# A change to a kernel

A Trainium2 kernel in raw Bass. Each change is traced through the code before it is run; then its result is given, and at the end why.

## The inputs

From the reference program:

~~~python
kernel_name = 'mk_adaln_attn_ffn_d1_seqx_r8_04c0f9'
~~~

The reference program's inputs, by name, type and shape:

~~~text
x: float32 [8, 128, 128]
itok_B_0_63: int32 [8]
condB_zX: float32 [8]
condB_zY: float32 [8]
condB_zR: float32 [8]
L0_cond_W: float32 [64, 128, 128]
L0_cond_b: float32 [64, 128]
L0_attn_Wq: float32 [128, 128]
L0_attn_bq: float32 [128]
L0_attn_Wk: float32 [128, 128]
L0_attn_bk: float32 [128]
L0_attn_Wv: float32 [128, 128]
L0_attn_bv: float32 [128]
L0_attn_Wo: float32 [128, 128]
L0_attn_bo: float32 [128]
L0_attn_Wq_lsr: float32 [16, 8, 32]
L0_attn_Wk_lsr: float32 [16, 8, 32]
L0_ffn_Wg: float32 [128, 8]
L0_ffn_W1: float32 [8, 128, 256]
L0_ffn_W2: float32 [8, 128, 256]
L0_ffn_W3: float32 [8, 256, 128]
~~~

## The kernel

This version passes the check below. Parts that the changes do not touch are left out, as marked.

~~~python
import concourse.bass as bass
from concourse import mybir
from contextlib import ExitStack
def adaln_attention_reaction_moe(
    nc: bass.Bass,
    x: bass.AP,
    category: bass.AP,
    coef_x: bass.AP,
    coef_y: bass.AP,
    coef_r: bass.AP,
    cond_w: bass.AP,
    cond_b: bass.AP,
# ... lines 13 to 27 left out
):
# ... lines 29 to 36 left out
    B, T, D = x.shape
    CATS = cond_w.shape[0]
    H, DH, RANK = wq_lsr.shape
    E, _, HID = w1.shape
    PAIRS = B // 2
    HALF = B // 2
    QR = 4
# ... lines 44 to 49 stand in the diff
    ctx = ExitStack()
    with ctx:
        def sb(name, shape, dt=F32):
            return ctx.enter_context(nc.sbuf_tensor(name, shape, dt))
        def pb(name):
# ... lines 55 to 60 stand in the diff
        proj_w = sb("proj_w", [128, 3, D])
        wk_nat = sb("wk_nat", [128, D])
        lsr_nat = sb("lsr_nat", [128, 2, RANK])
        cols_in = sb("cols_in", [128, 3])
        bo_rows = sb("bo_rows", [T, D])
        cat_row = sb("cat_row", [1, B], I32)
        cat_i = sb("cat_i", [CATS, B], I32)
        coef_rows = sb("coef_rows", [T, 3, B])
        w_gate_sb = sb("w_gate_sb", [D, E])
# ... lines 70 to 72 left out
        ident_b = sb("ident_b", [128, 128], BF16)
        causal_b = sb("causal_b", [T, QC, T], BF16)
        head_rows = sb("head_rows", [128, H])
# ... lines 76 to 82 left out
        fold = sb("fold", [128, 128])
        wkT = sb("wkT", [D, 128])
        bk_fold = sb("bk_fold", [128, 1])
        cat_f = sb("cat_f", [CATS, B])
        onehot = sb("onehot", [CATS, B])
        cond_bias = sb("cond_bias", [D, B])
# ... lines 89 to 101 stand in the diff
        probs = sb("probs", [T, 2, QC, T])
        row_sum = sb("row_sum", [T, 2, QC, QR])
        inv_sum = sb("inv_sum", [T, 2 * H])
        probsT = sb("probsT", [T, 2, QC, T])
# ... lines 106 to 124 left out
        pick = sb("pick", [T, 2, 2, E])
        gates = sb("gates", [T, 2, E])
        tanh_u = sb("tanh_u", [128, 2, 2 * T])
        silu_u = sb("silu_u", [128, 2, 2 * T])
# ... lines 129 to 134 stand in the diff
        ps_y = [pb("ps_y0"), pb("ps_y1")]
        ps_m = pb("ps_m")
        in_x = [sem("in_x0"), sem("in_x1")]
        in_cat = sem("in_cat")
# ... lines 139 to 144 stand in the diff
        in_rows = sem("in_rows")
        in_coef = sem("in_coef")
        in_gate = sem("in_gate")
# ... lines 148 to 151 left out
        c_heads = sem("c_heads")
# ... lines 153 to 161 left out
        wk_mm = sem("wk_mm")
# ... lines 163 to 173 left out
        hT_mm = sem("hT_mm")
        hT_cp = sem("hT_cp")
        q_mm = sem("q_mm")
        q_cp = sem("q_cp")
        k_mm = sem("k_mm")
# ... lines 179 to 187 stand in the diff
        pT_done = sem("pT_done")
        pT_cp = sem("pT_cp")
        av_done = sem("av_done")
        yraw_cp = sem("yraw_cp")
        inv_done = sem("inv_done")
# ... lines 193 to 207 left out
        duT_cp = sem("duT_cp")
# ... lines 209 to 211 left out
        top_done = sem("top_done")
# ... lines 213 to 224 left out
        acc_done = sem("acc_done")
        out_done = sem("out_done")
# ... lines 227 to 250 stand in the diff
            pool.memset(stencil[:, :], 0.0).then_inc(c_stencil, 1)
            pool.iota(part_i[:, :], pattern=[[0, 1]], base=0, channel_multiplier=1).then_inc(c_iota, 1)
            pool.iota(expert_i[:, :], pattern=[[1, E]], base=0, channel_multiplier=0).then_inc(c_iota, 1)
            pool.wait_ge(c_id, 1)
            pool.affine_select(out=ident[:, :], in_=ident[:, :], compare_op=ALU.not_equal, fill=1.0,
                               base=0, pattern=[[-1, 128]], channel_multiplier=1).then_inc(c_id, 1)
            pool.wait_ge(c_heads, 1)
            pool.affine_select(out=head_rows[:, :], in_=head_rows[:, :], compare_op=ALU.is_ge, fill=0.0,
                               base=0, pattern=[[-DH, H]], channel_multiplier=1).then_inc(c_heads, 1)
# ... lines 260 to 265 stand in the diff
            for n, (first, size, base, value) in enumerate(
                    [(0, T, 0, -2.0), (0, T, 1, 1.0), (0, T, -1, 1.0), (0, 1, -1, 2.0), (T - 1, 1, 2 - T, 2.0)]):
                pool.wait_ge(c_stencil, n + 1)
# ... lines 269 to 324 stand in the diff
                                                bias=neg_max[:, g % 2, c:c + 1],
                                                accum_out=row_sum[:, g // QR, c, g % QR:g % QR + 1])
                last.then_inc(exp_done, 1)
# ... lines 328 to 334 stand in the diff
            def copy_yT(p):
                act.wait_ge(yT_mm, p + 1)
                nc.scalar.activation(yT[:, :, :], ps_m[:, 0:2 * T].rearrange("h (b i) -> h b i", b=2), ACT.Identity,
                                     bias=cols_in[:, 2:3]).then_inc(yT_cp, 1)
            def reaction(p):
                act.wait_ge(x1_done, p + 1)
                act.wait_ge(coef_staged, p + 1)
                for b in range(2):
                    last = nc.scalar.activation(react[:, b, :], x1[:, b, 1:D + 1], ACT.Identity,
                                                scale=coef_p[:, 2, b:b + 1], bias=coef_p[:, 3, b:b + 1])
                last.then_inc(react_done, 1)
            def copy_duT(p):
                act.wait_ge(duT_mm, p + 1)
                nc.scalar.activation(duT[:, :, :], ps_m[:, 0:2 * T].rearrange("d (b s) -> d b s", b=2), ACT.Copy)\
                    .then_inc(duT_cp, 1)
            def tanh_slot(f, s):
                act.wait_ge(uv_done, SLOTS * f + s + 1)
                nc.scalar.activation(tanh_u[:, s % 2, :], ps_uv[s % 2][:, 0:2 * T], ACT.Tanh, scale=0.5)\
                    .then_inc(tanh_done, 1)
            def tanh_gap(f):
                act.wait_ge(gap_done, f + 1)
# ... lines 356 to 373 stand in the diff
                    act.wait_ge(in_w12[1], 16)
                nc.scalar.activation(w12_hi[:, :, 2 * q:2 * q + 2, :], w12_nat[:, :, 2 * q:2 * q + 2, :], ACT.Copy)\
                    .then_inc(hi_done, 1)
            act.wait_ge(lsr_tr, 1)
            nc.scalar.activation(lsrT[:, :, :], ps_s[1][0:RANK, 0:256].rearrange("r (i h) -> r i h", i=2), ACT.Copy)\
                .then_inc(lsr_cp, 1)
# ... lines 380 to 413 stand in the diff
                    tanh_gap(PAIRS - 1)
        @block.vector
        def _(dve):
            def row_max(p, g):
# ... lines 418 to 434 stand in the diff
            def invert_sums(p):
                dve.wait_ge(exp_done, GROUPS * (p + 1))
                nc.vector.reciprocal(inv_sum[:, :], row_sum[:, :, :, :].rearrange("i b c r -> i (b c r)"))\
                    .then_inc(inv_done, 1)
            def norm_y(p):
                dve.wait_ge(ytr_done, p + 1)
                dve.wait_ge(inv_done, p + 1)
                nc.vector.tensor_tensor(
                    y_nat[:, :, :].rearrange("i b (h d) -> i (b h) d", h=H),
                    ps_m[:, 0:2 * D].rearrange("i (n d) -> i n d", d=DH),
                    inv_sum[:, :].rearrange("i (n a) -> i n a", a=1).to_broadcast([T, 2 * H, DH]),
                    ALU.mult).then_inc(ynorm_done, 1)
            def first_residual(p):
                dve.wait_ge(o_done, p + 1)
# ... lines 449 to 455 stand in the diff
                dve.wait_ge(x1_done, p + 1)
                nc.vector.tensor_copy(x1[:, :, 0:D + 2:D + 1], x1[:, :, 2:D:D - 3]).then_inc(x1_edges, 1)
            def diffuse(p):
# ... lines 459 to 463 left out
                for b in range(2):
                    nc.vector.scalar_tensor_tensor(du_part[:, b, :], side_sum[:, b, :], coef_p[:, 0, b:b + 1],
                                                   react_x[:, b, :], ALU.mult, ALU.add).then_inc(dup_done, 1)
                dve.wait_ge(lap_done, p + 1)
                for b in range(2):
                    dve.wait_ge(dup_done, 2 * p + b + 1)
                    last = nc.vector.scalar_tensor_tensor(du[:, b, :], ps_m[:, D * b:D * b + D],
                                                          coef_p[:, 1, b:b + 1], du_part[:, b, :],
# ... lines 472 to 478 stand in the diff
                nc.vector.tensor_copy(duT_hi[:, :], flat).then_inc(duh_cp, 1)
                dve.wait_ge(duh_cp, p + 1)
                nc.vector.tensor_tensor(duT_lo[:, :], flat, duT_hi[:, :].bitcast(F32), ALU.subtract)\
                    .then_inc(dul_cp, 1)
            def rank_experts(f):
# ... lines 484 to 487 left out
                last.then_inc(top_done, 1)
                dve.wait_ge(top_done, f + 1)
                nc.vector.tensor_tensor(gap[:, :].rearrange("t (b a) -> t b a", a=1), top8[:, :, 0:1],
                                        top8[:, :, 1:2], ALU.subtract).then_inc(gap_done, 1)
# ... lines 492 to 496 left out
            def weigh_experts(f):
                dve.wait_ge(gap_tanh, f + 1)
                for k, sign in enumerate((0.25, -0.25)):
                    nc.vector.tensor_scalar(gate2[:, :, k:k + 1], gap_t[:, :].rearrange("t (b a) -> t b a", a=1),
                                            sign, 0.25, ALU.mult, ALU.add).then_inc(gate2_done, 1)
                dve.wait_ge(index_f, f + 1)
                dve.wait_ge(gate2_done, 2 * f + 2)
                for b in range(2):
                    for k in range(2):
                        nc.vector.tensor_scalar(pick[:, k, b, :], expert_f[:, :], top_f[:, b, k:k + 1],
                                                gate2[:, b, k:k + 1], ALU.is_equal, ALU.mult).then_inc(picked, 1)
# ... lines 508 to 510 left out
            def silu(f, s):
                dve.wait_ge(tanh_done, SLOTS * f + s + 1)
                nc.vector.scalar_tensor_tensor(silu_u[:, s % 2, :], tanh_u[:, s % 2, :], 1.0,
                                               ps_uv[s % 2][:, 0:2 * T], ALU.add, ALU.mult).then_inc(silu_done, 1)
            def gate_hidden(f, s):
                dve.wait_ge(silu_done, SLOTS * f + s + 1)
                nc.vector.tensor_tensor(hidden[:, s % 2, :, :].rearrange("h b t -> h (b t)"), silu_u[:, s % 2, :],
                                        ps_uv[s % 2][:, 2 * T:4 * T], ALU.mult).then_inc(hid_done, 1)
            def add_expert(f, e):
                dve.wait_ge(y_done, SLOTS * f + 2 * e + 2)
# ... lines 521 to 532 left out
            def bias_h(half):
                dve.wait_ge(hT_mm, half + 1)
                part = slice(HALF * half, HALF * half + HALF)
                nc.vector.tensor_tensor(hT[:, part, :], ps_uv[1][:, :].rearrange("d (b t) -> d b t", b=HALF),
                                        cond_bias[:, part].rearrange("d (b a) -> d b a", a=1)
                                        .to_broadcast([D, HALF, T]), ALU.add).then_inc(hT_cp, 1)
            def bias_k(half):
                dve.wait_ge(k_mm, half + 1)
                nc.vector.tensor_scalar(qk_all[:, 2 * half:2 * half + 2, 1, :],
                                        ps_y[1][:, :].rearrange("h (p t) -> h p t", p=2), bk_fold[:, 0:1], None,
                                        ALU.add).then_inc(k_cp, 1)
            def w1_rest(q):
                dve.wait_ge(hi_done, q + 1)
                nc.vector.tensor_tensor(w12_lo[:, 0, 2 * q:2 * q + 2, :], w12_nat[:, 0, 2 * q:2 * q + 2, :],
                                        w12_hi[:, 0, 2 * q:2 * q + 2, :].bitcast(F32), ALU.subtract)\
                    .then_inc(lo_done, 1)
            nc.vector.memset(v_pad[:, :, :], 0.0).then_inc(c_zero, 1)
            nc.vector.memset(result[:, :, :], 0.0).then_inc(out_done, 1)
            dve.wait_ge(c_id, 2)
            nc.vector.tensor_copy(ident_b[:, :], ident[:, :]).then_inc(c_id, 1)
            dve.wait_ge(in_cond_b, 32)
            dve.wait_ge(c_iota, 2)
            nc.vector.tensor_copy(cat_f[:, :], cat_i[:, :]).then_inc(cast_done, 1)
# ... lines 556 to 564 left out
            dve.wait_ge(c_heads, 3)
# ... lines 566 to 570 left out
            nc.vector.tensor_copy(cond_bias[:, :], ps_y[0][:, 0:B]).then_inc(cb_cp, 1)
            dve.wait_ge(cb_cp, 1)
            bias_h(0)
            dve.wait_ge(wk_mm, 1)
            nc.vector.tensor_copy(wkT[:, :], ps_y[1][:, 0:128]).then_inc(wk_cp, 1)
# ... lines 576 to 586 stand in the diff
            nc.vector.tensor_copy(coef[:, :, 0, :], rows(0)).then_inc(coef_done, 1)
            nc.vector.tensor_copy(coef[:, :, 1, :], rows(1)).then_inc(coef_done, 1)
# ... lines 589 to 619 stand in the diff
                    if s == 1:
                        weigh_experts(f)
# ... lines 622 to 641 stand in the diff
                if s == 0:
                    rank_experts(PAIRS - 1)
                if s == 1:
                    weigh_experts(PAIRS - 1)
# ... lines 646 to 649 left out
        def _(pe):
            mm = nc.tensor.matmul
            def transpose_x(half):
                pe.wait_ge(in_x[half], 16)
                if half:
                    pe.wait_ge(v_cp, half)
                for b in range(HALF):
                    last = nc.tensor.transpose(ps_uv[0][:, T * b:T * b + T], x_nat[:, HALF * half + b, :], ident[:, :])
                last.then_inc(xT_mm, 1)
            def condition(half):
                pe.wait_ge(xT_cp, half + 1)
                if half:
                    pe.wait_ge(hT_cp, half)
# ... lines 663 to 669 stand in the diff
                if half:
                    pe.wait_ge(q_cp, half)
                mm(ps_y[0][:, :], proj_wT[:, 0, :], hT[:, HALF * half:HALF * half + HALF, :],
                   start=True, stop=True).then_inc(q_mm, 1)
            def project_k(half):
                if half:
                    pe.wait_ge(k_cp, half)
                mm(ps_y[1][:, :], wkT[:, :], hT[:, HALF * half:HALF * half + HALF, :],
                   start=True, stop=True).then_inc(k_mm, 1)
            def project_v(half):
                pe.wait_ge(xT_cp, half + 1)
                for b in range(HALF):
                    last = mm(ps_uv[0][:, D * b:D * b + D], hT[:, HALF * half + b, :], proj_wT[:, 1, :],
                              start=True, stop=True)
                last.then_inc(v_mm, 1)
# ... lines 685 to 700 stand in the diff
                last.then_inc(pT_done, 1)
            def weigh_values(p, g):
                b, r = g // QR, g % QR
# ... lines 704 to 713 stand in the diff
                last.then_inc(av_done, 1)
            def transpose_y(p):
                pe.wait_ge(yraw_cp, 2 * p + 2)
# ... lines 717 to 719 left out
            def transpose_y_back(p):
                pe.wait_ge(ynorm_done, p + 1)
                for b in range(2):
                    last = nc.tensor.transpose(ps_m[:, T * b:T * b + T], y_nat[:, b, :], ident[:, :])
                last.then_inc(yT_mm, 1)
            def project_out(p):
                pe.wait_ge(yT_cp, p + 1)
                for b in range(2):
                    last = mm(ps_m[:, D * b:D * b + D], yT[:, b, :], proj_wT[:, 2, :], start=True, stop=True)
                last.then_inc(o_done, 1)
            def laplace_tokens(p):
                pe.wait_ge(x1_done, p + 1)
                mm(ps_m[:, 0:2 * D], stencil[:, :], x1[:, :, 1:D + 1], start=True, stop=True).then_inc(lap_done, 1)
            def transpose_du(p):
                pe.wait_ge(du_done, p + 1)
# ... lines 735 to 742 stand in the diff
            def expert_up(f, s):
# ... lines 744 to 746 left out
                if s >= 2:
                    pe.wait_ge(hid_done, SLOTS * f + s - 1)
# ... lines 749 to 756 left out
            def expert_down(f, s):
                e, c = s // 2, s % 2
                pe.wait_ge(hid_done, SLOTS * f + s + 1)
                if c == 0 and e >= 2:
                    pe.wait_ge(acc_done, E * f + e - 1)
                for b in range(2):
                    last = mm(ps_y[e % 2][:, D * b:D * b + D], hidden[:, s % 2, b, :], w3_sb[:, e, c, :],
# ... lines 764 to 770 stand in the diff
            pe.wait_ge(in_lsr, 32)
            for i in range(2):
                last = nc.tensor.transpose(ps_s[1][0:RANK, 128 * i:128 * i + 128], lsr_nat[:, i, :], ident[:, :])
# ... lines 774 to 776 left out
            mm(ps_t[:, 0:128], lsrT[:, 1, :], lsrT[:, 0, :], start=True, stop=True).then_inc(fold_mm, 1)
            pe.wait_ge(onehot_done, 1)
            mm(ps_y[0][:, 0:B], cond_b_sb[:, :], onehot[:, :], start=True, stop=True).then_inc(cb_mm, 1)
            condition(0)
            pe.wait_ge(fold_cp, 1)
# ... lines 782 to 788 stand in the diff
            pe.wait_ge(wk_cp, 2)
            project_k(0)
# ... lines 791 to 797 stand in the diff
                if 1 <= g <= GROUPS:
# ... lines 799 to 840 stand in the diff
                    expert_down(PAIRS - 1, s - 1)
            expert_down(PAIRS - 1, SLOTS - 1)
# ... lines 843 to 862 left out
~~~

## The check

Each version is built for the chip and then run in the instruction-level simulator with its race detector on. The run must end, and the outputs must be finite and agree with the reference within bounds. A version can fail by a data race, a semaphore race, a deadlock, NaN or inf, wrong values, a read of memory that it has not written, or a refusal by the build. The simulator fills memory that was never written with NaN and refuses most reads of bytes that still belong to an earlier tile.

## Change 1, to the kernel above

~~~diff
--- before.py
+++ after.py
@@ -44,6 +44,8 @@
     QC = H // QR
     SLOTS = 2 * E
     GROUPS = 2 * QR
+    PARTS = 3
+    STACK = PARTS * PARTS * DH
     SCALE = float(RANK) ** -0.5
     MASKED = -1e30
     assert D == T == H * DH == 128 and HID == 256 and B == 8 and QC == 4
@@ -55,6 +57,10 @@
             return ctx.enter_context(nc.psum_tensor(name, [128, 512], F32))
         def sem(name):
             return ctx.enter_context(nc.semaphore(name))
+        def stack_of(p, i, rows):
+            return stack[rows, i, :, :] if p == 1 else stack_kept[rows, i, max(0, p - 1), :, :]
+        def later(p):
+            return not isinstance(p, int) or p > 0
         x_nat = sb("x_nat", [T, B, D])
         cond_w_sb = sb("cond_w_sb", [D, B, D])
         cond_b_sb = sb("cond_b_sb", [CATS, D])
@@ -89,13 +95,15 @@
         w12_hi = sb("w12_hi", [D, 2, E, HID], F32R)
         w12_lo = sb("w12_lo", [D, 2, E, HID], F32R)
         coef = sb("coef", [T, PAIRS, 4, 2])
-        xT = sb("xT", [D, B, T])
+        xT = sb("xT", [D, HALF, T])
         hT = sb("hT", [D, B, T])
         qk_all = sb("qk_all", [128, PAIRS, 2, 2 * T])
+        qk_parts = sb("qk_parts", [128, PAIRS, PARTS, 2, 2 * T], BF16)
+        qk_rest = sb("qk_rest", [128, 2, 2 * T])
+        stack_kept = sb("stack_kept", [STACK, 2, PAIRS - 1, H, 2 * T], BF16)
         v_all = sb("v_all", [T, PAIRS, 2, D])
         xbo_all = sb("xbo_all", [T, PAIRS, 2, D])
-        qk = sb("qk", [128, 2, 2, T])
-        k_head = sb("k_head", [128, 2, QR, QC, T])
+        stack = sb("stack", [STACK, 2, H, 2 * T], BF16)
         v_pad = sb("v_pad", [T, 2 * QC, 160])
         coef_p = sb("coef_p", [T, 4, 2])
         neg_max = sb("neg_max", [T, 2, QC])
@@ -129,6 +137,8 @@
         hidden = sb("hidden", [128, 2, 2, T])
         acc = sb("acc", [T, 2, D])
         result = sb("result", [T, 2, D])
+        q_trip = nc.dram_tensor("q_trip", [PAIRS, PARTS, DH, H, 2 * T], BF16).ap()
+        k_trip = nc.dram_tensor("k_trip", [PAIRS, 2 * PARTS - 1, DH, H, 2 * T], BF16).ap()
         ps_uv = [pb("ps_uv0"), pb("ps_uv1")]
         ps_s = [pb("ps_s0"), pb("ps_s1")]
         ps_t = pb("ps_t")
@@ -139,6 +149,7 @@
         in_cond_w = [sem(f"in_cond_w{b}") for b in range(B)]
         in_cond_b = sem("in_cond_b")
         in_proj = sem("in_proj")
+        in_wo = sem("in_wo")
         in_wk = sem("in_wk")
         in_lsr = sem("in_lsr")
         in_cols = sem("in_cols")
@@ -179,9 +190,14 @@
         k_cp = sem("k_cp")
         v_mm = sem("v_mm")
         v_cp = sem("v_cp")
-        qk_staged = sem("qk_staged")
+        part_cp = [sem(f"part_cp{a}") for a in range(PARTS)]
+        rest_done = sem("rest_done")
+        q_out = [sem(f"q_out{p}") for p in range(PAIRS)]
+        k_out = [sem(f"k_out{p}") for p in range(PAIRS)]
+        q_in = [sem(f"q_in{p}") for p in range(PAIRS)]
+        k_in = [sem(f"k_in{p}") for p in range(PAIRS)]
+        stack_in = sem("stack_in")
         v_staged = sem("v_staged")
-        k_masked = sem("k_masked")
         s_done = sem("s_done")
         max_done = sem("max_done")
         exp_done = sem("exp_done")
@@ -227,24 +243,59 @@
         block = ctx.enter_context(nc.Block())
         @block.sync
         def _(sp):
+            def gather_weights(half):
+                for b in range(HALF * half, HALF * half + HALF):
+                    cat = sp.value_load(cat_row[0:1, b:b + 1], min_val=0, max_val=CATS - 1)
+                    sp.dma_start(cond_w_sb[:, b, :], cond_w[bass.ds(cat, 1), :, :].rearrange("a d h -> (a d) h"))\
+                      .then_inc(in_cond_w[b], 16)
+            def k_through_dram(p):
+                for a in range(PARTS):
+                    sp.wait_ge(part_cp[a], p + 1)
+                    for row in ([a, a + PARTS] if a < PARTS - 1 else [a]):
+                        sp.dma_start(k_trip[p, row].rearrange("d h t -> h d t"), qk_parts[:, p, a, 1, :])\
+                          .then_inc(k_out[p], 16)
+                sp.wait_ge(k_out[p], 16 * (2 * PARTS - 1))
+                for g in range(PARTS):
+                    rows = slice(PARTS * DH * g, PARTS * DH * (g + 1))
+                    sp.dma_start(stack_of(p, 1, rows),
+                                 k_trip[p, g:g + PARTS].rearrange("a d h t -> (a d) h t")).then_inc(k_in[p], 16)
+            def stage_stack(f):
+                for i in range(2):
+                    sp.dma_start(stack[:, i, :, :], stack_kept[:, i, bass.ds(f + 1, 1), :, :]
+                                 .rearrange("k p h t -> k (p h) t")).then_inc(stack_in, 16)
+            def store(f):
+                sp.wait_ge(acc_done, E * f + E)
+                sp.dma_start(out[bass.ds(2 * f, 2)].rearrange("b t d -> t b d"), result[:, :, :])\
+                  .then_inc(out_done, 16)
             sp.dma_start(cat_row[:, :], category.rearrange("(a b) -> a b", a=1)).then_inc(in_cat, 16)
             sp.dma_start(x_nat[:, 0:HALF, :], x[0:HALF].rearrange("b t d -> t b d")).then_inc(in_x[0], 16)
             sp.wait_ge(in_cat, 16)
-            for b in range(B):
-                cat = sp.value_load(cat_row[0:1, b:b + 1], min_val=0, max_val=CATS - 1)
-                sp.dma_start(cond_w_sb[:, b, :], cond_w[bass.ds(cat, 1), :, :].rearrange("a d h -> (a d) h"))\
-                  .then_inc(in_cond_w[b], 16)
+            gather_weights(0)
             sp.dma_start(x_nat[:, HALF:B, :], x[HALF:B].rearrange("b t d -> t b d")).then_inc(in_x[1], 16)
+            gather_weights(1)
+            k_through_dram(0)
             for i, w in enumerate((w1, w2)):
                 sp.dma_start(w12_nat[:, i, :, :], w.rearrange("e d h -> d e h")).then_inc(in_w12[i], 16)
             sp.dma_start(w3_sb[:, :, :, :], w3.rearrange("e (c h) d -> h e c d", c=2)).then_inc(in_w3, 16)
-            with sp.Fori(0, PAIRS) as f:
-                sp.wait_ge(acc_done, E * f + E)
-                sp.dma_start(out[bass.ds(2 * f, 2)].rearrange("b t d -> t b d"), result[:, :, :])\
-                  .then_inc(out_done, 16)
+            for p in range(1, PAIRS):
+                k_through_dram(p)
+            for p in range(2, PAIRS):
+                sp.wait_ge(k_in[p], 16 * PARTS)
+                sp.wait_ge(q_in[p], 16 * PARTS)
+            with sp.Fori(0, PAIRS - 2) as f:
+                sp.wait_ge(s_done, GROUPS * (f + 2))
+                stage_stack(f)
+                store(f)
+            store(PAIRS - 2)
+            store(PAIRS - 1)
             sp.wait_ge(out_done, 16 * PAIRS + 1)
         @block.gpsimd
         def _(pool):
+            pool.dma_start(cat_i[:, :], category.rearrange("(a b) -> a b", a=1).to_broadcast([CATS, B]))\
+                .then_inc(in_cond_b, 16)
+            pool.dma_start(cond_b_sb[:, :], cond_b).then_inc(in_cond_b, 16)
+            for i, v in enumerate((bk, bq, bv)):
+                pool.dma_start(cols_in[:, i:i + 1], v.rearrange("(p a) -> p a", a=1)).then_inc(in_cols, 16)
             pool.memset(ident[:, :], 0.0).then_inc(c_id, 1)
             pool.memset(causal_b[:, :, :], 0.0).then_inc(c_causal, 1)
             pool.memset(head_rows[:, :], 1.0).then_inc(c_heads, 1)
@@ -260,6 +311,12 @@
             pool.wait_ge(c_heads, 2)
             pool.affine_select(out=head_rows[:, :], in_=head_rows[:, :], compare_op=ALU.is_ge, fill=0.0,
                                base=DH - 1, pattern=[[DH, H]], channel_multiplier=-1).then_inc(c_heads, 1)
+            pool.dma_start(proj_w[:, 2, :], wo).then_inc(in_wo, 16)
+            pool.dma_start(bo_rows[:, :], bo.rearrange("(a d) -> a d", a=1).to_broadcast([T, D])).then_inc(in_rows, 16)
+            for i, v in enumerate((coef_x, coef_y, coef_r)):
+                pool.dma_start(coef_rows[:, i, :], v.rearrange("(a b) -> a b", a=1).to_broadcast([T, B]))\
+                    .then_inc(in_coef, 16)
+            pool.dma_start(w_gate_sb[:, :], w_gate).then_inc(in_gate, 16)
             pool.wait_ge(c_causal, 1)
             pool.affine_select(out=causal_b[:, :, :], in_=causal_b[:, :, :], compare_op=ALU.is_ge, fill=MASKED,
                                base=0, pattern=[[0, QC], [-1, T]], channel_multiplier=1).then_inc(c_causal, 1)
@@ -269,56 +326,47 @@
                 cells = stencil[:, first:first + size]
                 pool.affine_select(out=cells, in_=cells, compare_op=ALU.not_equal, fill=value,
                                    base=base, pattern=[[-1, size]], channel_multiplier=1).then_inc(c_stencil, 1)
-            def mask_keys(rows):
-                for r in rows:
-                    for c in range(QC):
-                        last = pool.tensor_scalar(k_head[:, :, r, c, :], qk[:, 1, :, :],
-                                                  head_rows[:, QR * c + r:QR * c + r + 1], 1.0, ALU.mult, ALU.mult)
-                    last.then_inc(k_masked, 1)
+            def q_through_dram(p):
+                for a in range(PARTS):
+                    pool.wait_ge(part_cp[a], p + 1)
+                    pool.dma_start(q_trip[p, a].rearrange("d h t -> h d t"), qk_parts[:, p, a, 0, :])\
+                        .then_inc(q_out[p], 16)
+                pool.wait_ge(q_out[p], 16 * PARTS)
+                for g in range(PARTS):
+                    rows = slice(PARTS * DH * g, PARTS * DH * (g + 1))
+                    pool.dma_start(stack_of(p, 0, rows),
+                                   q_trip[p].rearrange("a d h t -> (a d) h t")).then_inc(q_in[p], 16)
             def sides(p):
                 pool.wait_ge(x1_edges, p + 1)
                 pool.tensor_tensor(side_sum[:, :, :], x1[:, :, 0:D], x1[:, :, 2:D + 2], ALU.add)\
                     .then_inc(side_done, 1)
-            pool.wait_ge(c_heads, 3)
-            pool.wait_ge(qk_staged, 1)
-            mask_keys(range(QR))
+            q_through_dram(0)
             pool.wait_ge(in_rows, 16)
             for half in range(2):
                 pool.wait_ge(in_x[half], 16)
                 for b in range(HALF * half, HALF * half + HALF):
                     last = pool.tensor_tensor(xbo_all[:, b // 2, b % 2, :], x_nat[:, b, :], bo_rows[:, :], ALU.add)
                 last.then_inc(xbo_done, 1)
+            for p in range(1, PAIRS):
+                q_through_dram(p)
             for q in range(QC):
                 pool.wait_ge(hi_done, q + 1)
                 pool.tensor_tensor(w12_lo[:, 1, 2 * q:2 * q + 2, :], w12_nat[:, 1, 2 * q:2 * q + 2, :],
                                    w12_hi[:, 1, 2 * q:2 * q + 2, :].bitcast(F32), ALU.subtract).then_inc(lo_done, 1)
             sides(0)
-            pool.wait_ge(qk_staged, 2)
-            mask_keys(range(QR))
             with pool.Fori(0, PAIRS - 1) as f:
                 sides(f + 1)
-                mask_keys(range(QR))
         @block.scalar
         def _(act):
-            for i, w in enumerate((wq, wv, wo)):
-                act.dma_start(proj_w[:, i, :], w).then_inc(in_proj, 16)
             for i, w in enumerate((wq_lsr, wk_lsr)):
                 act.dma_start(lsr_nat[:, i, :], w.rearrange("h d r -> (h d) r")).then_inc(in_lsr, 16)
             act.dma_start(wk_nat[:, :], wk).then_inc(in_wk, 16)
-            act.dma_start(cat_i[:, :], category.rearrange("(a b) -> a b", a=1).to_broadcast([CATS, B]))\
-               .then_inc(in_cond_b, 16)
-            act.dma_start(cond_b_sb[:, :], cond_b).then_inc(in_cond_b, 16)
-            for i, v in enumerate((bq, bk, bv)):
-                act.dma_start(cols_in[:, i:i + 1], v.rearrange("(p a) -> p a", a=1)).then_inc(in_cols, 16)
-            act.dma_start(bo_rows[:, :], bo.rearrange("(a d) -> a d", a=1).to_broadcast([T, D])).then_inc(in_rows, 16)
-            for i, v in enumerate((coef_x, coef_y, coef_r)):
-                act.dma_start(coef_rows[:, i, :], v.rearrange("(a b) -> a b", a=1).to_broadcast([T, B]))\
-                   .then_inc(in_coef, 16)
-            act.dma_start(w_gate_sb[:, :], w_gate).then_inc(in_gate, 16)
+            for i, w in enumerate((wq, wv)):
+                act.dma_start(proj_w[:, i, :], w).then_inc(in_proj, 16)
             def exps(p, g):
                 G = GROUPS * p + g
                 act.wait_ge(max_done, G + 1)
-                if g >= 2 or not isinstance(p, int):
+                if g >= 2 or later(p):
                     act.wait_ge(pT_done, G - 1)
                 for c in range(QC):
                     last = nc.scalar.activation(probs[:, g % 2, c, :], ps_s[g % 2][:, T * c:T * c + T], ACT.Exp,
@@ -328,7 +376,7 @@
             def copy_probsT(p, g):
                 G = GROUPS * p + g
                 act.wait_ge(pT_done, G + 1)
-                if g >= 2 or not isinstance(p, int):
+                if g >= 2 or later(p):
                     act.wait_ge(av_done, G - 1)
                 nc.scalar.activation(probsT[:, g % 2, :, :], ps_t[:, :].rearrange("j (c i) -> j c i", c=QC), ACT.Copy)\
                     .then_inc(pT_cp, 1)
@@ -356,18 +404,24 @@
                 nc.scalar.activation(gap_t[:, :], gap[:, :], ACT.Tanh, scale=0.5).then_inc(gap_tanh, 1)
             def copy_xT(half):
                 act.wait_ge(xT_mm, half + 1)
-                nc.scalar.activation(xT[:, HALF * half:HALF * half + HALF, :],
+                if half:
+                    act.wait_ge(hT_mm, half)
+                nc.scalar.activation(xT[:, :, :],
                                      ps_uv[0][:, :].rearrange("d (b t) -> d b t", b=HALF), ACT.Copy).then_inc(xT_cp, 1)
             def copy_q(half):
                 act.wait_ge(q_mm, half + 1)
                 nc.scalar.activation(qk_all[:, 2 * half:2 * half + 2, 0, :],
                                      ps_y[0][:, :].rearrange("h (p t) -> h p t", p=2), ACT.Identity,
-                                     bias=cols_in[:, 0:1]).then_inc(q_cp, 1)
+                                     bias=cols_in[:, 1:2]).then_inc(q_cp, 1)
             def copy_v(half):
                 act.wait_ge(v_mm, half + 1)
                 nc.scalar.activation(v_all[:, 2 * half:2 * half + 2, :, :],
                                      ps_uv[0][:, :].rearrange("t (p b h) -> t p b h", p=2, b=2), ACT.Copy)\
                     .then_inc(v_cp, 1)
+            def first_part(p):
+                act.wait_ge(q_cp, p // 2 + 1)
+                act.wait_ge(k_cp, p // 2 + 1)
+                nc.scalar.activation(qk_parts[:, p, 0, :, :], qk_all[:, p, :, :], ACT.Copy).then_inc(part_cp[0], 1)
             def round_w12(q):
                 if q == 0:
                     act.wait_ge(in_w12[0], 16)
@@ -380,34 +434,51 @@
             copy_xT(0)
             act.wait_ge(in_cols, 48)
             copy_q(0)
+            first_part(0)
             copy_v(0)
-            fill = {0: [lambda: copy_xT(1)], 2: [lambda: copy_q(1)], 3: [lambda: copy_v(1), lambda: round_w12(0)],
-                    4: [lambda: round_w12(1)], 5: [lambda: round_w12(2)], 6: [lambda: round_w12(3)]}
-            for g in range(GROUPS + 1):
-                if g < GROUPS:
-                    exps(0, g)
-                if g >= 1:
-                    copy_probsT(0, g - 1)
-                for step in fill.get(g, []):
-                    step()
+            copy_xT(1)
+            first_part(1)
+            copy_q(1)
+            copy_v(1)
+            first_part(2)
+            first_part(3)
+            for g in range(GROUPS):
+                exps(0, g)
+                if g >= GROUPS - QC:
+                    round_w12(g - GROUPS + QC)
+            exps(1, 0)
             copy_yT(0)
+            exps(1, 1)
+            copy_probsT(1, 0)
             reaction(0)
             copy_duT(0)
-            with act.Fori(0, PAIRS - 1) as f:
+            copy_probsT(1, 1)
+            exps(1, 2)
+            copy_probsT(1, 2)
+            exps(1, 3)
+            copy_probsT(1, 3)
+            def body(f, ahead):
                 for s in range(SLOTS):
+                    if 2 <= s <= QR + 1:
+                        copy_probsT(f + 1, QR + s - 2)
+                    if ahead and s >= SLOTS - QR:
+                        copy_probsT(f + 2, s - SLOTS + QR)
                     tanh_slot(f, s)
-                    if s < GROUPS:
-                        exps(f + 1, s)
-                    if 1 <= s <= GROUPS:
-                        copy_probsT(f + 1, s - 1)
+                    if s < QR:
+                        exps(f + 1, QR + s)
+                    if ahead and 10 <= s < 10 + QR:
+                        exps(f + 2, s - 10)
                     if s == 0:
                         tanh_gap(f)
+                    if s == 7:
+                        copy_yT(f + 1)
+                    if s == 8:
+                        reaction(f + 1)
                     if s == 11:
-                        copy_yT(f + 1)
-                    if s == 12:
-                        reaction(f + 1)
-                    if s == 14:
                         copy_duT(f + 1)
+            with act.Fori(0, PAIRS - 2) as f:
+                body(f, True)
+            body(PAIRS - 2, False)
             for s in range(SLOTS):
                 tanh_slot(PAIRS - 1, s)
                 if s == 0:
@@ -418,17 +489,31 @@
                 dve.wait_ge(s_done, GROUPS * p + g + 1)
                 nc.vector.tensor_reduce(neg_max[:, g % 2, :], ps_s[g % 2][:, :].rearrange("i (c j) -> i c j", c=QC),
                                         AX, ALU.max, negate=True).then_inc(max_done, 1)
-            def stage_pair(p, gone):
-                if gone is not None:
-                    dve.wait_ge(s_done, GROUPS * gone)
-                nc.vector.tensor_copy(qk[:, :, :, :], qk_all[:, bass.ds(p, 1), :, :]
-                                      .rearrange("h p i (b t) -> h (p i) b t", b=2)).then_inc(qk_staged, 1)
-                if gone is not None:
-                    dve.wait_ge(av_done, GROUPS * gone)
+            def copy_probsT(p, g):
+                G = GROUPS * p + g
+                dve.wait_ge(pT_done, G + 1)
+                if g >= 2 or later(p):
+                    dve.wait_ge(av_done, G - 1)
+                nc.vector.tensor_copy(probsT[:, g % 2, :, :], ps_t[:, :].rearrange("j (c i) -> j c i", c=QC))\
+                    .then_inc(pT_cp, 1)
+            def stage_values(p):
+                if later(p):
+                    dve.wait_ge(av_done, GROUPS * p)
                 nc.vector.tensor_copy(
                     v_pad[:, :, :].rearrange("j n (r x) -> j n r x", r=QR)[:, :, :, 0:DH],
                     v_all[:, bass.ds(p, 1), :, :].rearrange("j p b (c r d) -> j (p b c) r d", c=QC, r=QR))\
                     .then_inc(v_staged, 1)
+            def other_parts(p):
+                dve.wait_ge(part_cp[0], p + 1)
+                if p:
+                    dve.wait_ge(part_cp[2], p)
+                nc.vector.tensor_tensor(qk_rest[:, :, :], qk_all[:, p, :, :], qk_parts[:, p, 0, :, :], ALU.subtract)\
+                    .then_inc(rest_done, 1)
+                dve.wait_ge(rest_done, p + 1)
+                nc.vector.tensor_copy(qk_parts[:, p, 1, :, :], qk_rest[:, :, :]).then_inc(part_cp[1], 1)
+                dve.wait_ge(part_cp[1], p + 1)
+                nc.vector.tensor_tensor(qk_parts[:, p, 2, :, :], qk_rest[:, :, :], qk_parts[:, p, 1, :, :],
+                                        ALU.subtract).then_inc(part_cp[2], 1)
             def copy_yraw(p, b):
                 dve.wait_ge(av_done, GROUPS * p + QR * (b + 1))
                 nc.vector.tensor_copy(yT_raw[:, b, :], ps_m[:, T * b:T * b + T]).then_inc(yraw_cp, 1)
@@ -449,7 +534,7 @@
                 nc.vector.tensor_tensor(x1[:, :, 1:D + 1], ps_m[:, 0:2 * D].rearrange("t (b d) -> t b d", b=2),
                                         xbo_all[:, bass.ds(p, 1), :, :].rearrange("t p b d -> t (p b) d"),
                                         ALU.add).then_inc(x1_done, 1)
-                if not isinstance(p, int):
+                if later(p):
                     dve.wait_ge(react_done, p)
                 nc.vector.tensor_copy(coef_p[:, :, :], coef[:, bass.ds(p, 1), :, :]
                                       .rearrange("t p k b -> t (p k) b")).then_inc(coef_staged, 1)
@@ -472,7 +557,7 @@
                                                           ALU.mult, ALU.add)
                 last.then_inc(du_done, 1)
             def split_duT(p):
-                if not isinstance(p, int):
+                if later(p):
                     dve.wait_ge(uv_done, SLOTS * p)
                 dve.wait_ge(duT_cp, p + 1)
                 flat = duT[:, :, :].rearrange("d b t -> d (b t)")
@@ -576,11 +661,13 @@
             nc.vector.tensor_copy(bk_fold[:, :], ps_y[1][:, 128:129]).then_inc(wk_cp, 1)
             dve.wait_ge(wk_cp, 2)
             bias_k(0)
-            dve.wait_ge(k_cp, 1)
-            dve.wait_ge(q_cp, 1)
+            other_parts(0)
+            bias_h(1)
             dve.wait_ge(v_cp, 1)
             dve.wait_ge(c_zero, 1)
-            stage_pair(0, None)
+            stage_values(0)
+            other_parts(1)
+            bias_k(1)
             dve.wait_ge(in_coef, 48)
             def rows(i):
                 return coef_rows[:, i, :].rearrange("t (p b) -> t p b", b=2)
@@ -589,31 +676,37 @@
             nc.vector.tensor_scalar(coef[:, :, 2, :], rows(2), -1.0, None, ALU.mult).then_inc(coef_done, 1)
             nc.vector.scalar_tensor_tensor(coef[:, :, 3, :], rows(0), -2.0, rows(2), ALU.mult, ALU.add)\
                 .then_inc(coef_done, 1)
-            fill = {1: [lambda: bias_h(1)], 3: [lambda: bias_k(1), lambda: copy_yraw(0, 0)],
-                    4: [lambda: w1_rest(0)], 5: [lambda: w1_rest(1), lambda: copy_yraw(0, 0)],
-                    6: [lambda: w1_rest(2)], 7: [lambda: w1_rest(3)]}
-            fill[3] = fill[3][:1]
+            fill = {1: [lambda: other_parts(2)], 2: [lambda: other_parts(3)], 4: [lambda: w1_rest(0)],
+                    5: [lambda: w1_rest(1), lambda: copy_yraw(0, 0)], 6: [lambda: w1_rest(2)], 7: [lambda: w1_rest(3)]}
             for g in range(GROUPS):
                 row_max(0, g)
+                if g >= 1:
+                    copy_probsT(0, g - 1)
                 for step in fill.get(g, []):
                     step()
+            copy_probsT(0, GROUPS - 1)
+            row_max(1, 0)
+            invert_sums(0)
             copy_yraw(0, 1)
-            invert_sums(0)
+            dve.wait_ge(v_cp, 2)
+            stage_values(1)
             norm_y(0)
-            dve.wait_ge(k_cp, 2)
-            dve.wait_ge(q_cp, 2)
-            dve.wait_ge(v_cp, 2)
-            stage_pair(1, 1)
+            row_max(1, 1)
             dve.wait_ge(xbo_done, 2)
             dve.wait_ge(coef_done, 4)
             first_residual(0)
             diffuse(0)
+            row_max(1, 2)
             split_duT(0)
-            with dve.Fori(0, PAIRS - 1) as f:
+            row_max(1, 3)
+            copy_yraw(1, 0)
+            def body(f, ahead):
                 for s in range(SLOTS):
                     silu(f, s)
-                    if s < GROUPS:
-                        row_max(f + 1, s)
+                    if s < QR:
+                        row_max(f + 1, QR + s)
+                    if ahead and 10 <= s < 10 + QR:
+                        row_max(f + 2, s - 10)
                     gate_hidden(f, s)
                     if s == 0:
                         rank_experts(f)
@@ -622,20 +715,24 @@
                     if s >= 2 and s % 2 == 0:
                         add_expert(f, s // 2 - 1)
                     if s == 5:
-                        copy_yraw(f + 1, 0)
-                    if s == 9:
                         copy_yraw(f + 1, 1)
                         invert_sums(f + 1)
-                    if s == 10:
+                    if s == 6:
                         norm_y(f + 1)
-                        stage_pair((f + 2) % PAIRS, f + 2)
-                    if s == 12:
+                        if ahead:
+                            stage_values(f + 2)
+                    if s == 8:
                         first_residual(f + 1)
-                    if s == 13:
+                    if s == 9:
                         diffuse(f + 1)
-                    if s == 15:
+                    if s == SLOTS - 1:
                         split_duT(f + 1)
+                        if ahead:
+                            copy_yraw(f + 2, 0)
                 add_expert(f, E - 1)
+            with dve.Fori(0, PAIRS - 2) as f:
+                body(f, True)
+            body(PAIRS - 2, False)
             for s in range(SLOTS):
                 silu(PAIRS - 1, s)
                 gate_hidden(PAIRS - 1, s)
@@ -663,7 +760,7 @@
                 for b in range(HALF):
                     pe.wait_ge(in_cond_w[HALF * half + b], 16)
                     last = mm(ps_uv[1][:, T * b:T * b + T], cond_w_sb[:, HALF * half + b, :],
-                              xT[:, HALF * half + b, :], start=True, stop=True)
+                              xT[:, b, :], start=True, stop=True)
                 last.then_inc(hT_mm, 1)
             def project_q(half):
                 pe.wait_ge(hT_cp, half + 1)
@@ -685,16 +782,26 @@
             def scores(p, g):
                 G = GROUPS * p + g
                 b, r = g // QR, g % QR
-                pe.wait_ge(k_masked, QR * p + r + 1)
-                if g >= 2 or not isinstance(p, int):
+                first_pair = isinstance(p, int) and p == 0
+                if g == 0:
+                    if isinstance(p, int) and p < 2:
+                        pe.wait_ge(q_in[p], 16 * PARTS)
+                        pe.wait_ge(k_in[p], 16 * PARTS)
+                    else:
+                        pe.wait_ge(stack_in, 32 * (p - 1))
+                if g >= 2 or later(p):
                     pe.wait_ge(exp_done, G - 1)
-                mm(ps_s[g % 2][:, :], ident_b[:, :], causal_b[:, :, :], start=True, stop=False)
-                mm(ps_s[g % 2][:, :], qk[:, 0, b, :], k_head[:, b, r, :, :], start=False, stop=True)\
-                    .then_inc(s_done, 1)
+                mm(ps_s[g % 2][:, :], ident_b[:, :], causal_b[:, :, :], start=True, stop=False, skip_group_check=True)
+                for c in range(QC):
+                    h = QR * c + r
+                    q, k = (stack_kept[:, i, 0, h, T * b:T * b + T] if first_pair else stack[:, i, h, T * b:T * b + T]
+                            for i in range(2))
+                    last = mm(ps_s[g % 2][:, T * c:T * c + T], q, k, start=False, stop=True, skip_group_check=True)
+                last.then_inc(s_done, 1)
             def transpose_probs(p, g):
                 G = GROUPS * p + g
                 pe.wait_ge(exp_done, G + 1)
-                if g >= 1 or not isinstance(p, int):
+                if g >= 1 or later(p):
                     pe.wait_ge(pT_cp, G)
                 for c in range(QC):
                     last = nc.tensor.transpose(ps_t[:, T * c:T * c + T], probs[:, g % 2, c, :], ident[:, :])
@@ -704,10 +811,12 @@
                 pe.wait_ge(pT_cp, GROUPS * p + g + 1)
                 if g == 0:
                     pe.wait_ge(v_staged, p + 1)
-                    if not isinstance(p, int):
-                        pe.wait_ge(top_done, p)
+                    if later(p):
+                        pe.wait_ge(duT_cp, p)
                 if g == QR:
                     pe.wait_ge(yraw_cp, 2 * p + 1)
+                    if later(p):
+                        pe.wait_ge(top_done, p)
                 for c in range(QC):
                     last = mm(ps_m[32 * c:32 * c + 32, T * b:T * b + T], v_pad[:, QC * b + c, 32 * r:32 * r + 32],
                               probsT[:, g % 2, c, :], start=r == 0, stop=r == QR - 1)
@@ -735,8 +844,10 @@
                 for b in range(2):
                     last = nc.tensor.transpose(ps_m[:, T * b:T * b + T], du[:, b, :], ident[:, :])
                 last.then_inc(duT_mm, 1)
-            def score_experts(p):
+            def score_experts(p, ahead=True):
                 pe.wait_ge(duT_cp, p + 1)
+                if ahead:
+                    pe.wait_ge(yraw_cp, 2 * p + 3)
                 for b in range(2):
                     last = mm(ps_m[:, E * b:E * b + E], duT[:, b, :], w_gate_sb[:, :], start=True, stop=True)
                 last.then_inc(lg_mm, 1)
@@ -764,7 +875,8 @@
                               start=c == 0 and b == 0, stop=c == 1, skip_group_check=True)
                 last.then_inc(y_done, 1)
             pe.wait_ge(c_id, 2)
-            pe.wait_ge(in_proj, 48)
+            pe.wait_ge(in_proj, 32)
+            pe.wait_ge(in_wo, 16)
             for i in range(3):
                 last = nc.tensor.transpose(ps_s[0][:, 128 * i:128 * i + 128], proj_w[:, i, :], ident[:, :])
             last.then_inc(proj_tr, 1)
@@ -782,7 +894,7 @@
             pe.wait_ge(in_wk, 16)
             pe.wait_ge(in_cols, 48)
             mm(ps_y[1][:, 0:128], wk_nat[:, :], fold[:, :], start=True, stop=True)
-            mm(ps_y[1][:, 128:129], fold[:, :], cols_in[:, 1:2], start=True, stop=True).then_inc(wk_mm, 1)
+            mm(ps_y[1][:, 128:129], fold[:, :], cols_in[:, 0:1], start=True, stop=True).then_inc(wk_mm, 1)
             pe.wait_ge(proj_cp, 1)
             pe.wait_ge(cb_cp, 1)
             project_q(0)
@@ -791,7 +903,11 @@
             project_v(0)
             pe.wait_ge(c_id, 3)
             pe.wait_ge(c_causal, 2)
-            fill = {0: transpose_x, 1: condition, 2: project_q, 3: lambda half: (project_k(half), project_v(half))}
+            transpose_x(1)
+            condition(1)
+            project_q(1)
+            project_k(1)
+            project_v(1)
             for g in range(GROUPS + 2):
                 if g < GROUPS:
                     scores(0, g)
@@ -799,42 +915,60 @@
                     transpose_probs(0, g - 1)
                 if g >= 2:
                     weigh_values(0, g - 2)
-                if g in fill:
-                    fill[g](1)
+            scores(1, 0)
             transpose_y(0)
+            transpose_probs(1, 0)
             transpose_y_back(0)
+            scores(1, 1)
             project_out(0)
+            transpose_probs(1, 1)
             pe.wait_ge(c_stencil, 6)
             laplace_tokens(0)
             transpose_du(0)
+            scores(1, 2)
+            weigh_values(1, 0)
+            weigh_values(1, 1)
+            scores(1, 3)
+            transpose_probs(1, 2)
+            weigh_values(1, 2)
+            transpose_probs(1, 3)
+            weigh_values(1, 3)
             pe.wait_ge(in_gate, 16)
             score_experts(0)
             pe.wait_ge(lo_done, 2 * QC)
             pe.wait_ge(in_w3, 16)
-            with pe.Fori(0, PAIRS - 1) as f:
+            def body(f, ahead):
                 for s in range(SLOTS):
                     expert_up(f, s)
-                    if s < GROUPS:
-                        scores(f + 1, s)
-                    if s == SLOTS - 1:
-                        score_experts(f + 1)
+                    if s < QR:
+                        scores(f + 1, QR + s)
+                    if ahead and 10 <= s < 10 + QR:
+                        scores(f + 2, s - 10)
                     if s >= 1:
                         expert_down(f, s - 1)
-                    if 1 <= s <= GROUPS:
-                        transpose_probs(f + 1, s - 1)
-                    if 2 <= s <= GROUPS + 1:
-                        weigh_values(f + 1, s - 2)
-                    if s == 10:
+                    if 1 <= s <= QR:
+                        transpose_probs(f + 1, QR + s - 1)
+                    if ahead and 11 <= s < 11 + QR:
+                        transpose_probs(f + 2, s - 11)
+                    if 2 <= s <= QR + 1:
+                        weigh_values(f + 1, QR + s - 2)
+                    if ahead and 12 <= s < 12 + QR:
+                        weigh_values(f + 2, s - 12)
+                    if s == 6:
                         transpose_y(f + 1)
+                    if s == 7:
+                        transpose_y_back(f + 1)
+                    if s == 8:
+                        project_out(f + 1)
+                    if s == 9:
+                        laplace_tokens(f + 1)
                     if s == 11:
-                        transpose_y_back(f + 1)
-                    if s == 12:
-                        project_out(f + 1)
-                    if s == 13:
-                        laplace_tokens(f + 1)
-                    if s == 14:
                         transpose_du(f + 1)
                 expert_down(f, SLOTS - 1)
+                score_experts(f + 1, ahead)
+            with pe.Fori(0, PAIRS - 2) as f:
+                body(f, True)
+            body(PAIRS - 2, False)
             for s in range(SLOTS):
                 expert_up(PAIRS - 1, s)
                 if s >= 1:
~~~

### Trace

1. Hunks in order.
- Constants: PARTS=3, and STACK = 9·DH. With H·DH=128, QC=4 and QR=4, H=16 and DH=8, so STACK=72.
- Helpers `stack_of` and `later`.
- SBUF: `xT` halved; `qk_parts`, `qk_rest`, `stack_kept` and `stack` added; `qk` and `k_head` removed. DRAM: `q_trip`, `k_trip`.
- Semaphores: `part_cp`, `rest_done`, `q_out`, `k_out`, `q_in`, `k_in`, `stack_in` and `in_wo` added; `qk_staged` and `k_masked` removed.
- SP: DRAM round trip for k, `stage_stack`, `store`.
- Pool: input DMAs moved here, `q_through_dram` in place of `mask_keys`.
- ACT: `first_part`, new order, pair 1 begun in the prologue.
- DVE: `copy_probsT` for pair 0, `stage_values`, `other_parts`, new prologue and body.
- PE: per-head scores, new waits on `ps_m`, new prologue and body.

2. Do the three parts make the full product? `k_trip` rows are k0,k1,k2,k0,k1, and group g takes rows g to g+2. Against q0,q1,q2 that gives k0,k1,k2, then k1,k2,k0, then k2,k0,k1, so all nine products occur once. The sum runs over 72 partitions. Closed.

3. Are the round trips ordered? `sp.wait_ge(k_out[p], 16 * (2 * PARTS - 1))` is 80 for five stores; Pool waits 48 for three. The reloads follow, and PE waits 48 on each of `q_in` and `k_in`. The store has a `h d t` DRAM view against a [128, 256] SBUF view. Element order agrees (partition h·8+d). Whether the builder wants equal shapes is not something the Trainium skill says, and the verdict does not rest on it.

4. Is `stack` overwritten too soon? `stage_stack(0)` waits `s_done` ≥ 16, which is all of pair 1, and copies kept index 1 (pair 2). `stage_stack(1)` waits 24 and copies index 2 (pair 3). PE waits `stack_in` 32 before `scores(2,0)` and 64 before `scores(3,0)`. SP waited `q_in` and `k_in` for pairs 2 and 3 before the loop. Closed.

5. Halved `xT`: `copy_xT(1)` waits `hT_mm` ≥ 1, the end of the matmuls that read half 0. `qk_rest` for p waits `part_cp[2]` ≥ p, the end of its last reader. The bk/bq swap is consistent: `cols_in[:, 0:1]` feeds the fold and `cols_in[:, 1:2]` feeds `copy_q`. Closed.

6. Startup cycle? PE runs `transpose_x(1)` after `v_cp` 1, then `condition(1)` after `xT_cp` 2. ACT reaches `copy_xT(1)` after `copy_v(0)`. DVE reaches `bias_h(1)` after `other_parts(0)`, which needs `first_part(0)` only. Then `hT_cp`=2 frees `project_q(1)`. No cycle.

7. `ps_m` shared by pairs: `weigh_values(1,0)` waits `duT_cp` ≥ 1, so the transposed du has been read. `score_experts(0)` uses `start=True`; the Trainium skill's PSUM page says this clears the written-bits of the whole bank in the written quadrants. By then groups 0 to 3 of pair 1 have finished and `yraw_cp` ≥ 3 shows them copied. Group 4 starts afresh after `top_done` ≥ 1. In the body `score_experts(f+1)` waits 2(f+1)+3 = 2f+5, which `copy_yraw(f+2,0)` at slot 15 delivers. Closed.

8. Body cycle? At slot 11 PE issues `scores(f+2,1)`, `transpose_probs(f+2,0)`, then `transpose_du(f+1)`. ACT at slot 11 runs `exps(f+2,1)`, then `copy_duT(f+1)`. At slot 12 PE's `weigh_values(f+2,0)` needs `duT_cp` f+2, and ACT has passed it. At slot 15 `weigh_values(f+2,3)` precedes `copy_yraw(f+2,0)`. No cycle.

9. Single buffers now shared by overlapping pairs: `probs` slot 0 is rewritten by `exps(1,0)` after `pT_done` ≥ 7, so group 6 has been transposed. `probsT` keeps the `av_done` G−1 wait. `pT_cp` passes from DVE (8 increments) to ACT; PE's `transpose_probs(1,0)` waits 8 first, so the increments are ordered.

10. `row_sum` is [T, 2, QC, QR], with no pair index. Exps write it by `accum_out=row_sum[:, g // QR, c, g % QR:g % QR + 1]`. `invert_sums(p)` reads all of it. What holds `exps(p+1, 0)` back until that read ends? In `exps` the only waits are `max_done` ≥ G+1 and `pT_done` ≥ G−1. Through these two waits, protection can come only from DVE placing `invert_sums(p)` before `row_max(p+1, 0)`.

11. Body: `invert_sums(f+1)` stands at slot 5, and `norm_y(f+1)` makes DVE wait for `inv_done` at slot 6. `row_max(f+2,0)` is at slot 10, so its `max_done` follows the read. Ordered.

12. Prologue: DVE has `copy_probsT(0, GROUPS - 1)`, `row_max(1, 0)`, `invert_sums(0)`, in that order. `row_max(1,0)` raises `max_done` to 9. ACT, after `exps(0,7)` and `round_w12(3)`, has `exps(1, 0)`: `max_done` ≥ 9 is met, and `pT_done` ≥ 7 was met earlier. It writes `row_sum[:, 0, c, 0]` for c = 0 to 3.

13. `invert_sums(0)` waits `exp_done` ≥ 8 and then reads those same columns, b=0, r=0. No wait on ACT names `inv_done`; its only printed wait is DVE's `norm_y`. PE cannot carry the order either: `scores(1,0)` waits `exp_done` ≥ 7, and the next PE step that depends on the inverse is `transpose_y_back(0)`, of which `exps(1,0)` has no need. The read and the write start from the same release and nothing orders them. The old order had `invert_sums(0)` ahead of every `row_max` of pair 1. The suspicion stands.

14. Weighing: the engines are independent streams synchronised only by semaphores, as the Trainium skill's overview says. The missing order holds in every schedule; overlap or a wrong inverse depends on timing, but the detector sees the unordered pair either way. The other traced places close. The forecast is a data race on `row_sum` between `invert_sums(0)` and `exps(1, 0)`.

Verdict before the run: it fails with a data race (chance of passing: 7 in 100).

### Result

The version failed with a data race.

~~~text
RaceCondition: Single-core race (core 0)
WRITE(row_sum) without proper synchronization with prior op READ(row_sum) which is DVE instruction #56, but this WRITE is only synchronized with DVE instructions through #55.
Prior Instruction I-938 : DVE Reciprocal wait:S[exp_done]>=8 out=[dt.float32@inv_sum_set:[[32, 128], [1, 32]]] in=[dt.float32@row_sum_set:[[32, 128], [1, 32]]]  update:S[inv_done]++1
Current Instruction I-480 : ACT Activation wait:S[pT_done]>=7 out=[dt.float32@probs_set:[[1024, 128], [1, 128]], dt.float32@row_sum_set:[[32, 128], [1, 1]]] in=[dt.float32@ps_s0_set:[[512, 128], [1, 128]], dt.float32@neg_max_set:[[8, 128], [1, 1]], 1, 0] func=ActivationFunctionType.Exp 
~~~

## Trying a fix

Steps 12 and 13 found this: I-938, DVE #56, is `invert_sums(0)`, and I-480 is `exps(1, 0)`, covered only through #55, `row_max(1, 0)`. With `row_sum` kept without a pair index, a repair must order the read before that write; an ACT wait on `inv_done` does so wherever `row_max` stands.

~~~diff
--- before.py
+++ after.py
@@ -367,4 +367,6 @@
                 G = GROUPS * p + g
                 act.wait_ge(max_done, G + 1)
+                if g == 0 and later(p):
+                    act.wait_ge(inv_done, p)
                 if g >= 2 or later(p):
                     act.wait_ge(pT_done, G - 1)
~~~

The wait asks for 1 before `exps(1, 0)` and f+2 before `exps(f+2, 0)`, which `invert_sums(f+1)` supplies at slot 5. `invert_sums(0)` needs only `exp_done` 8, from pair 0, so no cycle forms. Each later `inv_done` increment follows the exps behind its wait, so the semaphore does not race. What remains is a second fault hidden by the first, in the reordered `ps_m` traffic or the DRAM round trips, or wrong values. Chance of passing: 82 in 100.

The patched version passed the check.

The run confirms that the wait removes the race and exposes no second fault in the simulator; the patched version was not run on a chip. It cures the fault. It gives up the overlap of `exps(1, 0)` with `invert_sums(0)`; in the loop the order already held. The forecast's "needs only `exp_done` 8" is false: `invert_sums(0)` queues behind `row_max(1, 0)`, which waits `s_done` ≥ 9. Still no cycle: `scores(1, 0)` waits `exp_done` ≥ 7, `q_in[1]` and `k_in[1]`, and neither these nor the PE steps queued ahead of it need `exps(1, 0)`.

## Why change 1 failed

A write over a buffer that another engine reads must be ordered after the last read of the old contents. Before the change, `norm_y(0)` made DVE wait on `inv_done` before any pair-1 `row_max`, so `max_done` carried the order. The Trainium skill's architecture overview calls unsynchronised concurrent access a real hazard: a chip could scale pair 0's group 0 (`b` = 0, `r` = 0) by pair 1's sums when the write wins; `exps(1, 1)` is held by `row_max(1, 1)`, which stands after `norm_y(0)`. How often is not measured.

The trace in hindsight. Steps 10, 12 and 13 decided it and hold: they name the missing pair index, the early `row_max(1, 0)` and the absence of an ACT wait on `inv_done`. Only step 13's phrase "start from the same release" is loose: the read waits `exp_done` ≥ 8 behind `row_max(1, 0)` in DVE's queue, while the write waits `max_done` ≥ 9 and `pT_done` ≥ 7; the missing order does not rest on that phrase. Step 3 left open whether the builder accepts the round-trip views; the patched version keeps those lines and passed, so the build and the simulator accept them. The same pass supports, in the simulator, the closings on `stack`, `xT`, `ps_m` and the body's order. Step 11's order in the loop also holds without the new wait, through `norm_y(f+1)` at slot 6.

To carry over. When a change starts the next pair's work before the previous pair has finished, list the buffers without a pair index and check that each early writer on another engine is held, directly or through a chain of waits, until the last read has completed; a producer's semaphore raised ahead of that read on the reader's queue does not cover it.
